# A change to a kernel

A Trainium2 kernel in Tile. Each change is traced through the code before it is run; then its result is given, and at the end why.

## The inputs

From the reference program:

~~~python
kernel_name = 'mk_seq_preln_d1_jaxref_r4_95ad8f'
~~~

The reference program's inputs, by name, type and shape:

~~~text
L0_attn_hidden_states: float32 [1, 2048, 512]
L0_attn_Wq: float32 [512, 512]
L0_attn_Wk: float32 [512, 512]
L0_attn_Wv: float32 [512, 512]
L0_attn_Wb: float32 [512, 8]
L0_attn_conv_q: float32 [512, 4]
L0_attn_conv_k: float32 [512, 4]
L0_attn_conv_v: float32 [512, 4]
L0_attn_norm_w: float32 [64]
L0_attn_Wo: float32 [512, 512]
L0_ffn_gate_w: float32 [16, 512]
L0_ffn_expert_up_w: float32 [16, 704, 512]
L0_ffn_expert_down_w: float32 [16, 512, 352]
L0_ffn_shared_up_w: float32 [1408, 512]
L0_ffn_shared_down_w: float32 [512, 704]
~~~

## The kernel

This version passes the check below. Parts that the changes do not touch are left out, as marked.

~~~python
from contextlib import ExitStack, nullcontext
import numpy as np
import concourse.bass as bass
import concourse.tile as tile
from concourse import mybir
from concourse._compat import with_exitstack
F32 = mybir.dt.float32
F32R = mybir.dt.float32r
I32 = mybir.dt.int32
AF = mybir.ActivationFunctionType
ALU = mybir.AluOpType
AX = mybir.AxisListType
P = 128
T = 2048
D = 512
KC = D // P
H = 8
DH = 64
NTAP = 4
NCHUNK = T // P
TS = 512
CPS = TS // P
NSTEP = T // TS
B = 32
NB = P // B
NE = 16
NG = 4
EPG = NE // NG
TOPG = 2
TOPK = 4
F = 352
NSH = 2
NU = 80
# ... lines 34 to 40 stand in the diff
WUP = KC * 2 * F
WLEN = WUP + 3 * D
def constants():
    i = np.arange(P)[:, None]
    j = np.arange(P)[None, :]
    index = np.where(j < NCHUNK, i + P * j, i)
# ... lines 47 to 49 left out
    row = np.concatenate([before(NG), before(NE), P * np.arange(NCHUNK), P * (2 * np.arange(NCHUNK // 2) + 1),
                          np.arange(NE), 1 + np.arange(TOPK)])
    row = np.broadcast_to(row.astype(np.float32), (P, row.size))
    return np.ascontiguousarray(big), np.ascontiguousarray(row)
def side(*gens):
    live = [[g, 0, n] for g, n in gens]
    while live:
        x = min(live, key=lambda x: (x[1] + 1) / x[2])
        try:
            next(x[0])
# ... lines 60 to 63 left out
def run(*gens):
    for _ in side(*gens):
        pass
def take(g, n):
    for _ in range(n):
        if next(g, run) is run:
            return
        yield
def late(g, n):
    for _ in range(n):
# ... lines 74 to 78 left out
class Router:
    def __init__(self, ctx, tc, bank, cb, crow, lgs, dids):
        self.tc, self.nc, self.bank, self.dids = tc, tc.nc, bank, dids
        nc = tc.nc
        self.keep = ctx.enter_context(tc.tile_pool(name="rkeep", bufs=1, reuse_waits="tile"))
        self.tmp = ctx.enter_context(tc.tile_pool(name="rtmp", bufs=1, reuse_waits="tile"))
        self.ident, self.ustrict, self.ones, index = (cb[:, i, :] for i in range(4))
        self.part = index[:, NCHUNK:NCHUNK + 1]
        keep = self.keep
        cd = keep.tile([P, crow.shape[1]], F32, name="cd")
        nc.sync.dma_start(out=cd, in_=crow)
        rows, o = [], 0
        for n in (NG * NG, NE * NE, NCHUNK, NCHUNK // 2, NE, TOPK):
            rows.append(cd[:, o:o + n])
            o += n
        self.lt_g, self.lt_e, self.c_step, self.c_pair, self.c_e, self.c_k = rows
        self.lgs = lgs
        self.sel = keep.tile([P, NCHUNK, NE], F32, name="sel")
        self.rank = keep.tile([P, NCHUNK, NE], F32, name="rank")
# ... lines 98 to 103 stand in the diff
        nc.vector.tensor_scalar(self.region, self.c_e, float(T), None, ALU.mult)
        self.tok32 = keep.tile([P, NCHUNK], I32, name="tok32")
        nc.vector.tensor_copy(self.tok32, index[:, 0:NCHUNK])
        zero = self.tmp.tile([P, NE * T // P], I32, tag="first", name="zero")
# ... lines 108 to 114 stand in the diff
        nc, ct = self.nc, vals.shape[1]
        full = [P, ct, n, n]
        other = vals.unsqueeze(2).broadcast_to(full)
        own = vals.unsqueeze(3).broadcast_to(full)
        gt = self.tmp.tile(full, F32, tag="first", name="gt")
        nc.vector.tensor_tensor(gt, other, own, ALU.is_gt)
        eq = self.tmp.tile(full, F32, tag="equal", name="eq")
        nc.vector.tensor_tensor(eq, other, own, ALU.is_equal)
        lt = lt.rearrange("p (a b) -> p a b", a=n).unsqueeze(1).broadcast_to(full)
        nc.vector.tensor_tensor(eq, eq, lt, ALU.mult)
        nc.vector.tensor_tensor(gt, gt, eq, ALU.add)
        rank = self.small(name, [ct, n])
        nc.vector.tensor_reduce(rank, gt, AX.X, ALU.add)
        nc.vector.tensor_scalar(rank, rank, keep - 0.5, None, ALU.is_lt)
        return rank
    def which(self, c0, ct):
        k4 = [P, ct, TOPK, NE]
        is_k = self.tmp.tile(k4, F32, tag="is_k", name="is_k")
        self.nc.vector.tensor_tensor(is_k, self.nth[:, c0:c0 + ct, :].unsqueeze(2).broadcast_to(k4),
                                     self.c_k.unsqueeze(1).unsqueeze(3).broadcast_to(k4), ALU.is_equal)
        return is_k
    def route(self, c0, ct):
        nc, tc = self.nc, self.tc
        cc = slice(c0, c0 + ct)
        full = [P, ct, NE]
        lg = self.lgs[:, cc, :]
        lg_g = lg.rearrange("p c (g e) -> p c g e", g=NG)
        def each(v):
            return v.unsqueeze(2).broadcast_to(full)
        mx = self.small("gmx", [ct])
        nc.vector.tensor_reduce(mx, lg, AX.X, ALU.max)
        ex = self.small("gex", [ct, NE])
        nc.vector.tensor_tensor(ex, lg, each(mx), ALU.subtract)
        nc.scalar.activation(ex, ex, AF.Exp)
        gm = self.small("ggm", [ct, NG])
        nc.vector.tensor_reduce(gm, lg_g, AX.X, ALU.max)
        gsel = self.first(gm, NG, TOPG, self.lt_g, "gsel")
        gneg = self.small("gneg", [ct, NG])
        nc.vector.tensor_scalar(gneg, gsel, 1.0, 3e38, ALU.subtract, ALU.mult)
        ml = self.small("gml", [ct, NE])
        ml_g = ml.rearrange("p c (g e) -> p c g e", g=NG)
        nc.vector.tensor_tensor(ml_g, lg_g, gsel.unsqueeze(3).broadcast_to([P, ct, NG, EPG]), ALU.mult)
        nc.vector.tensor_tensor(ml_g, ml_g, gneg.unsqueeze(3).broadcast_to([P, ct, NG, EPG]), ALU.add)
        yield
        s = self.first(ml, NE, TOPK, self.lt_e, "esel")
        sel = self.sel[:, cc, :]
        nc.vector.tensor_copy(sel, s)
        yield
        ps = self.bank("rank")[:, 0:ct * NE].rearrange("p (c e) -> p c e", c=ct)
        for i in range(ct):
            c = c0 + i
            nc.tensor.matmul(ps[:, i, :], self.ustrict, self.sel[:, c, :], start=True, stop=(c == 0))
            if c:
# ... lines 168 to 176 stand in the diff
            dst = self.small("cum", [ct, NE])
            nc.vector.tensor_copy(dst[:, :, 0:step], src[:, :, 0:step])
            nc.vector.tensor_tensor(dst[:, :, step:], src[:, :, step:], src[:, :, 0:NE - step], ALU.add)
            src, step = dst, 2 * step
        nc.vector.tensor_tensor(self.nth[:, cc, :], src, sel, ALU.mult)
        k4 = [P, ct, TOPK, NE]
        is_k = self.which(c0, ct)
        rank = self.rank[:, cc, :]
        nc.vector.tensor_copy(rank, ps)
        pos = self.small("pos", [ct, NE])
        nc.vector.tensor_tensor(pos, rank, self.region.unsqueeze(1).broadcast_to(full), ALU.add)
        by_k = self.tmp.tile(k4, F32, tag="equal", name="by_k")
# ... lines 189 to 205 stand in the diff
        nc.vector.reciprocal(zs, zs)
        nc.vector.tensor_tensor(ex, ex, each(zs), ALU.mult)
        nc.vector.tensor_tensor(ex, ex, sel, ALU.mult)
        ws = self.small("gws", [ct])
        nc.vector.tensor_reduce(ws, ex, AX.X, ALU.add)
        nc.vector.tensor_scalar(ws, ws, 1e-20, None, ALU.add)
        nc.vector.reciprocal(ws, ws)
        nc.vector.tensor_tensor(ex, ex, each(ws), ALU.mult)
        by_k = self.tmp.tile(k4, F32, tag="equal", name="by_k2")
# ... lines 215 to 220 stand in the diff
        nc.tensor.matmul(pt[:, 0:NE], self.ones, self.csum, start=True, stop=True)
        tot = self.small("tot", [NE])
        nc.vector.tensor_copy(tot, pt[:, 0:NE])
        def table(n):
            return self.tmp.tile([P, NE, n], F32, tag="first", name="table")
        def steps(cst, n, name):
            t = table(n)
            nc.vector.tensor_tensor(t, tot.unsqueeze(2).broadcast_to([P, NE, n]),
                                    cst.unsqueeze(1).broadcast_to([P, NE, n]), ALU.is_gt)
            r = self.small(name, [NE])
            nc.vector.tensor_reduce(r, t, AX.X, ALU.add)
            return r
        def before(v, name):
            t = table(NE)
            nc.vector.tensor_tensor(t, self.lt_e.rearrange("p (a b) -> p a b", a=NE),
                                    v.unsqueeze(1).broadcast_to([P, NE, NE]), ALU.mult)
            r = self.small(name, [NE])
            nc.vector.tensor_reduce(r, t, AX.X, ALU.add)
            return r
        def new(name, a, b, op):
# ... lines 241 to 246 left out
        units = steps(self.c_step, NCHUNK, "units")
        pairs = steps(self.c_pair, NCHUNK // 2, "pairs")
# ... lines 249 to 257 left out
        two = new("two", pairs, 2.0, ALU.mult)
        lo = new("ulo", pb, 2.0, ALU.mult)
        hi = new("uhi", lo, two, ALU.add)
# ... lines 261 to 264 left out
        nc.vector.tensor_scalar(a, lo, self.part, None, ALU.is_le)
        b = self.small("ub", [NE])
        nc.vector.tensor_scalar(b, hi, self.part, None, ALU.is_gt)
        nc.vector.tensor_tensor(a, a, b, ALU.mult)
        nc.vector.tensor_scalar(b, own, self.part, None, ALU.is_equal)
        at = new("at", self.c_e, float(T // P), ALU.mult)
        in_pair = new("inp", at, lo, ALU.subtract)
        nc.vector.tensor_scalar(in_pair, in_pair, self.part, None, ALU.add)
        nc.vector.tensor_tensor(in_pair, in_pair, a, ALU.mult)
        alone = new("alone", at, two, ALU.add)
# ... lines 275 to 279 left out
        nc.vector.tensor_reduce(ue, a, AX.X, ALU.add)
        ur = self.small("ur", [1])
        nc.vector.tensor_reduce(ur, in_pair, AX.X, ALU.add)
        ur32 = self.tmp.tile([P, 1], I32, name="ur32")
        nc.vector.tensor_copy(ur32, ur)
        pe = self.bank("ue")
        nc.tensor.matmul(pe[0:1, 0:P], ue, self.ident, start=True, stop=True)
        nc.vector.tensor_copy(self.exp32, pe[0:1, 0:P])
        ids = self.tmp.tile([P, P], I32, tag="ids", name="ids")
        nc.gpsimd.indirect_dma_start(
            out=ids, out_offset=None, in_=self.dids.rearrange("(a b) o -> a (b o)", b=P),
            in_offset=bass.IndirectOffsetOnAxis(ap=ur32, axis=0))
        idf = self.tmp.tile([P, P], F32, tag="idf", name="idf")
        nc.vector.tensor_copy(idf, ids)
        pi = self.bank("ids")
# ... lines 295 to 297 left out
    def places(self):
        nc = self.nc
        pb, pairs, su = self.end
        full = [P, NCHUNK, NE]
# ... lines 302 to 310 left out
        pos = self.tmp.tile(full, F32, tag="first", name="pos")
# ... lines 312 to 316 left out
        place = self.small("placey", [NCHUNK, TOPK])
# ... lines 318 to 324 left out
class Experts:
    LOAD = 3
    NPIECE = 8
    def __init__(self, ctx, tc, bank, router, x1d, x2d, xn2d, xn2td, ys, wexp, wsh, out):
        self.tc, self.nc, self.bank, self.router = tc, tc.nc, bank, router
        self.x1d, self.x2d, self.xn2d, self.xn2td, self.ys = x1d, x2d, xn2d, xn2td, ys
        self.wexp, self.wsh, self.out = wexp, wsh, out
        self.m2 = ctx.enter_context(tc.tile_pool(name="m2", bufs=2, reuse_waits="tile"))
        self.m3 = ctx.enter_context(tc.tile_pool(name="m3", bufs=3, reuse_waits="tile"))
# ... lines 334 to 342 left out
    def weights(self, pool, ups, downs, ahead, src):
# ... lines 344 to 353 left out
        for _ in range(ahead - 1):
# ... lines 355 to 358 left out
        for tag, bufs, n in (("up", ups, WUP), ("down", downs, WLEN - WUP)):
            hi = pool.tile([P, n], F32R, tag=tag + "h", name=tag + "h", bufs=bufs)
            lo = pool.tile([P, n], F32R, tag=tag + "l", name=tag + "l", bufs=bufs)
# ... lines 362 to 373 left out
    def split(self, src, n, name):
        hi = self.m3.tile([P, n, P], F32R, tag=name + "h", name=name + "h")
        lo = self.m3.tile([P, n, P], F32R, tag=name + "l", name=name + "l")
# ... lines 377 to 383 left out
    def up_proj(self, unit, w):
        nc = self.nc
        gu = self.bank("gu", 2).rearrange("p (n f) -> p n f", n=2)[:, :, 0:F]
        for k in range(KC):
            for i, (xp, wp) in enumerate(self.products(unit.x, w, k)):
                for n in range(2):
                    c0 = k * 2 * F + n * F
# ... lines 391 to 413 left out
    def combined(self, c, acc, y):
        nc, r = self.nc, self.router
        for k in range(TOPK):
            yk = self.yk_pool.tile([P, D], F32, tag="yk", name="yk", bufs=6)
            nc.gpsimd.indirect_dma_start(
                out=yk, out_offset=None, in_=self.ys,
                in_offset=bass.IndirectOffsetOnAxis(ap=r.pos32[:, c, k:k + 1], axis=0))
# ... lines 421 to 423 left out
    def pipeline(self, slots):
        units = [(u, n) for n, (_, us) in enumerate(slots) for u in us]
        coming = None
        def fetch(n):
            g = slots[n][0]()
            next(g)
            return n, g
        def on(c):
            got = next(c[1], None)
            if got is not None:
                self.w[c[0]] = got
            return got is not None
        coming = fetch(0)
        while on(coming):
# ... lines 438 to 441 left out
        def load(upto):
            nonlocal loaded
            while loaded < min(upto, N) and units[loaded][1] < self.open:
# ... lines 445 to 449 left out
        for i in range(N + 2):
            n = units[i][1] if i < N else None
            if i < N:
                if coming is not None and n == coming[0]:
                    while on(coming):
# ... lines 455 to 457 left out
                if coming is None and n + 1 < min(self.open, len(slots)):
                    coming = fetch(n + 1)
# ... lines 460 to 471 left out
            if i < N and coming is not None:
                left = 2 if i + 1 < N and units[i + 1][1] == n else 1
                for _ in range(self.NPIECE // left):
                    on(coming)
            yield
class Shared:
    def __init__(self, m, c, last):
        self.m, self.c, self.last = m, c, last
        self.tok = slice(c * P, (c + 1) * P)
    def load(self):
        self.xt = self.m.m3.tile([P, KC, P], F32, tag="xin", name="xt")
        self.m.nc.sync.dma_start(out=self.xt, in_=self.m.xn2td[self.c])
    def enter(self):
        self.x = self.m.split(self.xt, KC, "x")
    def ready(self):
        self.acc = self.m.m3.tile([P, D], F32, tag="acc", name="acc")
        self.m.nc.sync.dma_start(out=self.acc, in_=(self.m.x2d if self.last else self.m.x1d)[self.tok, :])
    def leave(self):
        if self.last:
            self.m.combined(self.c, self.acc, self.y)
        else:
            self.m.nc.vector.tensor_tensor(self.acc, self.acc, self.y, ALU.add)
            self.m.nc.sync.dma_start(out=self.m.x2d[self.tok, :], in_=self.acc)
class Routed:
    def __init__(self, m, u):
        self.m, self.u = m, u
    def load(self):
        m = self.m
        self.xu = m.m3.tile([P, D], F32, tag="xin", name="xu")
        m.nc.gpsimd.indirect_dma_start(
            out=self.xu, out_offset=None, in_=m.xn2d,
            in_offset=bass.IndirectOffsetOnAxis(ap=m.router.idx32[:, self.u:self.u + 1], axis=0))
    def enter(self):
        self.x = self.m.turned(self.xu, KC, "x")
    def ready(self):
        pass
    def leave(self):
        yo = self.m.m2.tile([P, D], F32, tag="yo", name="yo")
        self.m.nc.scalar.copy(yo, self.y)
# ... lines 511 to 517 stand in the diff
    def share(pool, **kinds):
        for kind, (bufs, names) in kinds.items():
            for n in names.split():
                banks[n] = pool, kind, bufs
    def bank(name, n=1):
        pool, kind, bufs = banks[name]
        return pool.tile([P, n * 512], F32, tag=kind, name=name, bufs=bufs)
    psr_scope, psa_scope, psm_scope, psc_scope, psg_scope = (ExitStack() for _ in range(5))
    psr = psr_scope.enter_context(tc.tile_pool(name="psr", bufs=1, space=PSUM))
    share(psr, state=(1, "ks w t s rank"))
# ... lines 528 to 534 stand in the diff
    rec = rec_scope.enter_context(tc.tile_pool(name="rec", bufs=1, side="right", reuse_waits="tile"))
    proj = proj_scope.enter_context(tc.tile_pool(name="proj", bufs=2, side="right", reuse_waits="tile"))
    post = post_scope.enter_context(tc.tile_pool(name="post", bufs=2, reuse_waits="tile"))
    fs = post_scope.enter_context(tc.tile_pool(name="fs", bufs=1, reuse_waits="tile"))
    x_sb = {}
    def load_x(s):
        for c in range(s * CPS, (s + 1) * CPS):
            x_sb[c] = proj.tile([P, D], F32, tag="x", name="x", bufs=CPS + 1)
# ... lines 543 to 549 left out
    nhalf = const.tile([P, H], F32, name="nhalf")
    half = const.tile([P, H], F32, name="half")
    nc.gpsimd.memset(nhalf, -0.5)
    nc.gpsimd.memset(half, 0.5)
    d2 = const.tile([P, NCHUNK, H], F32, name="d2")
    ak = const.tile([P, NCHUNK, H], F32, name="ak")
    lgs = const.tile([P, NCHUNK, NE], F32, name="lgs")
    hist = proj.tile([P, 3, KC, NTAP - 1], F32, name="hist", bufs=1)
    nc.gpsimd.memset(hist, 0.0)
    def halves(src, hi, lo):
        nc.scalar.copy(hi, src)
        nc.vector.tensor_tensor(lo, src, hi.bitcast(F32), ALU.subtract)
    w_parts = {}
    def split_weights(n):
        hi = proj.tile([P, KC, D], F32R, tag="whi", name="whi", bufs=3)
        lo = proj.tile([P, KC, D], F32R, tag="wlo", name="wlo", bufs=3)
        w_parts[n] = hi, lo
        for k in range(KC):
            raw = proj.tile([P, D], F32, tag="q", name="wraw")
# ... lines 569 to 579 stand in the diff
            nc.tensor.transpose(ps[:, k, :], src[:, k * P:(k + 1) * P], ident)
        return ps
    def moments(src, ve, name):
        st = small.tile([P, 6], F32, tag="st", name="st")
        nc.vector.bn_stats(st, src)
        mv = small.tile([P, 2], F32, tag=name, name="mv", bufs=5)
        nc.vector.bn_aggr(mv, st)
        nc.vector.tensor_scalar(ve, mv[:, 1:2], 1e-5, None, ALU.add)
        return mv
    def normed(s):
        for c in range(s * CPS, (s + 1) * CPS):
            ve = small.tile([P, 1], F32, name="ve")
            mv = moments(x_sb[c], ve, "mv")
            rs = small.tile([P, 1], F32, name="rs")
            nc.gpsimd.tensor_tensor(rs, ve, nhalf[:, 0:1], ALU.pow)
            nc.vector.tensor_scalar(x_sb[c], x_sb[c], mv[:, 0:1], rs, ALU.subtract, ALU.mult)
            yield
    xps = {}
    def enter(s):
        xp = xps[s] = proj.tile([P, 2, KC, TS], F32R, tag="xp", name="xp")
        for i in range(CPS):
            tok = slice(i * P, (i + 1) * P)
            halves(turned(x_sb.pop(s * CPS + i), "xt"), xp[:, 0, :, tok], xp[:, 1, :, tok])
# ... lines 603 to 605 left out
    def mixed(s, n, b, dest):
        ps = bank("proj")
        blk = slice(b * P, (b + 1) * P)
        hi, lo = w_parts[n]
        xp = xps[s]
        for k in range(KC):
            for i, (w, part) in enumerate(((hi, 0), (hi, 1), (lo, 0))):
# ... lines 613 to 618 left out
        nc.scalar.copy(raw[:, 0:NTAP - 1], hist[:, n, b, :])
        nc.scalar.copy(hist[:, n, b, :], ps[:, TS - NTAP + 1:])
        nc.scalar.copy(raw[:, NTAP - 1:], ps)
        who = CONV[n][b]
        y = proj.tile([P, TS], F32, tag="y" + who, name="y")
        nc.scalar.activation(y, ps, AF.Identity, scale=taps[:, NTAP - 1:])
        for tap in range(NTAP - 1):
# ... lines 626 to 632 left out
            else:
                nc.gpsimd.tensor_tensor(t, old, w.broadcast_to([P, TS]), ALU.mult)
# ... lines 635 to 639 left out
    def keys(s):
        kfs[s] = post.tile([P, KC, TS], F32, tag="feat", name="kf")
# ... lines 642 to 645 left out
        ps = bank("beta")[:, 0:CPS * 2 * H].rearrange("p (c n) -> p c n", c=CPS)
        xp = xps[s]
        for i in range(CPS):
            tok = slice(i * P, (i + 1) * P)
# ... lines 650 to 656 left out
        lo = small.tile([P, CPS, H], F32, name="blo")
        nc.vector.tensor_copy(lo, ps[:, :, H:2 * H])
        lg = small.tile([P, CPS, H], F32, name="blg")
        nc.vector.tensor_tensor(lg, lo, ps[:, :, 0:H], ALU.add)
# ... lines 661 to 663 left out
    def values(s):
        vfs[s] = post.tile([P, KC, TS], F32, tag="feat", name="vf")
        cc = slice(s * CPS, (s + 1) * CPS)
        for b in range(KC):
            yield from mixed(s, 2, b, vfs[s][:, b, :])
        for b in range(KC):
            q = proj.tile([P, TS], F32, tag="q", name="q")
            yield from mixed(s, 0, b, q)
            nc.sync.dma_start(out=dqf[cc, :, b, :].rearrange("c p t -> p c t"),
                              in_=q.rearrange("p (c t) -> p c t", c=CPS))
            if b == 1:
                for i in range(CPS):
                    turn_values(s, i)
                    if i % 2:
                        yield
    def by_head(t):
        return t.rearrange("p (h d) -> p h d", h=H)
    def turn_values(s, i):
        c = s * CPS + i
        ps = bank("vtok")
# ... lines 684 to 686 left out
        nc.vector.tensor_tensor(by_head(vt), by_head(ps), ak[:, c, :].unsqueeze(2).broadcast_to([P, H, DH]), ALU.mult)
        nc.sync.dma_start(out=dv[c], in_=vt)
    def grams(s):
        y, beta = kfs.pop(s), bl.pop(s)
        for i in range(CPS):
            c = s * CPS + i
            tok = slice(i * P, (i + 1) * P)
            ps = bank("ktok")
            for b in range(KC):
                nc.tensor.transpose(ps[:, b * P:(b + 1) * P], y[:, b, tok], ident)
            kt = post.tile([P, D], F32, name="kt")
            nc.scalar.copy(kt, ps)
            nc.sync.dma_start(out=dk[c], in_=kt)
            nc.sync.dma_start(out=dkf[c], in_=y[:, :, tok])
            sq = post.tile([P, D], F32, name="sq", bufs=1)
            nc.gpsimd.tensor_tensor(sq, kt, kt, ALU.mult)
            ss = small.tile([P, H], F32, name="ss")
            nc.vector.tensor_reduce(ss, by_head(sq), AX.X, ALU.add)
            nc.vector.tensor_scalar(ss, ss, 1e-6, None, ALU.add)
            nc.gpsimd.tensor_tensor(ak[:, c, :], ss, half, ALU.pow)
            a2 = small.tile([P, H], F32, name="a2")
            nc.vector.reciprocal(a2, ss)
            nc.vector.tensor_tensor(d2[:, c, :], a2, beta[:, i, :], ALU.mult)
            nd2 = small.tile([P, H], F32, name="nd2")
            nc.vector.tensor_scalar(nd2, d2[:, c, :], -1.0, None, ALU.mult)
            yield
            tg = post.tile([P, H, P], F32, name="tg", bufs=1)
            for j in range(2):
                r = slice(j * DH, (j + 1) * DH)
                ps = bank("gram").rearrange("p (b t) -> p b t", b=KC)
                for b in range(KC):
                    nc.tensor.matmul(ps[:, b], y[r, b, tok], y[r, b, tok], start=True, stop=True)
                for b in range(KC):
                    h = 2 * b + j
                    nc.scalar.activation(tg[:, h, :], ps[:, b], AF.Identity, scale=nd2[:, h:h + 1])
            nc.sync.dma_start(out=dt[c], in_=tg[0:2 * B, :, 2 * B:4 * B])
            for b in range(NB):
                r = slice(b * B, (b + 1) * B)
                nc.sync.dma_start(out=dg[s, i, :, b].rearrange("h j i -> j h i"), in_=tg[r, :, r])
            for n in range(2):
                r = slice(2 * n * B, (2 * n + 1) * B)
                nc.sync.dma_start(out=dg12[s, n, :, i], in_=tg[r, :, (2 * n + 1) * B:(2 * n + 2) * B])
            yield
    def substitute(s):
        g = fs.tile([P, B, B], F32, tag="g", name="g")
        nc.sync.dma_start(out=g, in_=dg[s].rearrange("c h b j i -> (c h b) j i"))
        X = fs.tile([P, B, B], F32, tag="X", name="X")
        nc.gpsimd.memset(X, 0.0)
        nc.gpsimd.memset(X.rearrange("p i m -> p (i m)")[:, 0:B * B:B + 1], 1.0)
        yield
        for j in range(B - 1):
            n, m = B - 1 - j, j + 1
            tmp = fs.tile([P, 256], F32, name="tmp", bufs=2)
            t = tmp[:, 0:n * m].rearrange("p (i m) -> p i m", i=n)
            nc.vector.tensor_tensor(t, g[:, j, m:].unsqueeze(2).broadcast_to([P, n, m]),
# ... lines 742 to 760 stand in the diff
                              in_=dx[s, :, :, b].rearrange("c h j i -> j c h i"))
        yield
# ... lines 763 to 774 stand in the diff
            yield
            ps = bank("mx").rearrange("p (c h m) -> p c h m", c=2, h=H)
            for cx in range(2):
                for h in range(H):
# ... lines 779 to 798 stand in the diff
        names = "kf", "v", "t", "k"
        if s == 0:
            fetch(0, *names)
        for c in range(s * CPS, (s + 1) * CPS):
            xt = xtw[s % 2][:, c % CPS]
            old, new = S[c % 2], S[(c + 1) % 2]
            kf, v, t, k = (ins.pop((n, c)) for n in names)
            nc.sync.dma_start(out=dst[c], in_=old)
            ps = bank("ks")
            for b in range(KC):
# ... lines 809 to 846 stand in the diff
            with tc.high_priority(offset=AHEAD):
                got = next(g, run)
                if got is run:
                    return
                if got is not None:
                    last[:] = [got]
            yield
    last = []
    def behind(g):
        while True:
            with tc.issue_after(last[0]) if last else nullcontext():
# ... lines 858 to 864 stand in the diff
    nc.sync.dma_start(out=wb_raw, in_=wb.rearrange("(k p) h -> p k h", p=P))
    nc.sync.dma_start(out=cb[:, 1:4, :], in_=cbig[:, 1:4, :])
    def step(s):
        return behind(steps(enter(s), keys(s))), NKEY
    def norm_late(s):
        return late(normed(s), 6), CPS + 6
    def hops(n):
        return first(take(recs, n)), n
    run((normed(0), CPS), (enter(0), CPS))
    run((keys(0), 10), (normed(1), CPS), (split_weights(2), KC))
    run(step(1), (grams(0), NGRAM), (split_weights(0), KC), norm_late(2))
    subs = [substitute(s) for s in range(NSTEP)]
# ... lines 877 to 886 stand in the diff
    proj_scope.close()
    post_scope.close()
    out_scope = ExitStack()
    psc = psc_scope.enter_context(tc.tile_pool(name="psc", bufs=1, space=PSUM))
    share(psc, main=(4, "pgram qtok ot wo xt2 lg pt y"), o=(1, "o"))
    op = out_scope.enter_context(tc.tile_pool(name="op", bufs=2, side="right", reuse_waits="tile"))
# ... lines 893 to 896 left out
    def prepare():
        for j in range(2):
            nc.sync.dma_start(out=nw[j * DH:(j + 1) * DH, :], in_=norm_w.unsqueeze(1))
# ... lines 900 to 909 left out
    def read(k, c, **names):
        for n, (src, bufs) in names.items():
            src = src[c]
            t = op.tile(list(src.shape), F32, tag="i" + n, name=n, bufs=bufs)
            nc.sync.dma_start(out=t, in_=src)
            setattr(k, n, t)
    def scores(c, k):
        k.p = op.tile([P, H, P], F32, name="pg")
        for j in range(2):
            r = slice(j * DH, (j + 1) * DH)
            ps = bank("pgram").rearrange("p (b t) -> p b t", b=KC)
            for b in range(KC):
                nc.tensor.matmul(ps[:, b], k.kf[r, b, :], k.qf[r, b, :], start=True, stop=True)
            nc.scalar.copy(k.p[:, j:H:2, :], ps)
        nc.gpsimd.affine_select(out=k.p, in_=k.p, pattern=[[0, H], [1, P]], compare_op=ALU.is_ge,
                                fill=0.0, base=0, channel_multiplier=-1)
        yield
        ps = bank("qtok")
# ... lines 928 to 932 left out
        nc.vector.tensor_reduce(ss, by_head(sq), AX.X, ALU.add)
# ... lines 934 to 936 left out
    def mix(c, k):
        ps = bank("o")
        for b in range(KC):
            nc.tensor.matmul(ps[:, b * P:(b + 1) * P], k.qf[:, b, :], k.S[:, b, :], start=True, stop=False)
            for j in range(2):
                h = 2 * b + j
                cols = slice(h * DH, (h + 1) * DH)
                nc.tensor.matmul(ps[:, cols], k.p[:, h, :], k.Y[:, cols], start=False, stop=(j == 1))
# ... lines 945 to 949 left out
        nc.vector.tensor_reduce(so, by_head(osq), AX.X, ALU.add)
        se = small.tile([P, H], F32, name="se")
        nc.vector.scalar_tensor_tensor(se, so, 1.0 / DH, k.qq, ALU.mult, ALU.add)
        ro = small.tile([P, H], F32, name="ro")
        nc.gpsimd.tensor_tensor(ro, se, nhalf, ALU.pow)
        k.on = op.tile([P, D], F32, name="on")
        nc.vector.tensor_tensor(by_head(k.on), by_head(ps), ro.unsqueeze(2).broadcast_to([P, H, DH]), ALU.mult)
# ... lines 957 to 963 left out
    def project_out(c, k):
        tok = slice(c * P, (c + 1) * P)
        ps = bank("wo")
# ... lines 967 to 969 left out
                                 start=(b == 0 and i == 0), stop=(b == KC - 1 and i == 2))
            if b % 2:
                yield
        x1 = op.tile([P, D], F32, name="x1", bufs=1)
        nc.vector.tensor_tensor(x1, k.x, ps, ALU.add)
        nc.sync.dma_start(out=x1d[tok, :], in_=x1)
# ... lines 976 to 982 stand in the diff
        yield
    def turn_norm(c, k):
        k.xt = op.tile([P, KC, P], F32, name="xt2")
        nc.scalar.copy(k.xt, turned(k.xn, "xt2"))
        nc.sync.dma_start(out=xn2td[c], in_=k.xt)
    def logits(c, k):
        ps = bank("lg")
        for b in range(KC):
            nc.tensor.matmul(ps[:, 0:NE], k.xt[:, b, :], gate_sb[:, b, :], start=(b == 0), stop=(b == KC - 1))
        nc.vector.tensor_copy(lgs[:, c, :], ps[:, 0:NE])
    psg = psg_scope.enter_context(tc.tile_pool(name="psg", bufs=1, space=PSUM, side="right"))
    share(psg, gu=(1, "gu"))
    router = Router(ctx, tc, bank, cb, crow, lgs, dids)
    ex = Experts(ctx, tc, bank, router, x1d, x2d, xn2d, xn2td, ys, wexp, wsh, out)
# ... lines 997 to 999 left out
    slots = [(lambda: ex.weights(shw, 1, 1, 2, wsh[0]), [Shared(ex, c, False) for c in range(NCHUNK)])]
    single = 2 * NPAIR
    for n in range(NPAIR):
        slots.append((lambda u=2 * n: ex.expert_weights(wts[0], u), [Routed(ex, 2 * n), Routed(ex, 2 * n + 1)]))
        if n % 2:
            slots.append((lambda u=single: ex.expert_weights(wts[0], u), [Routed(ex, single)]))
            single += 1
    slots.append((lambda: ex.weights(wts[0], 2, 3, 5, wsh[1]), [Shared(ex, c, True) for c in range(NCHUNK)]))
    pipe = ex.pipeline(slots)
    NUNIT, NROUTE = 8, 4
    def units(n):
        while ex.begun <= n:
            next(pipe)
            yield
    chunks = {}
    def ready(c):
        if c < NCHUNK:
            chunks[c] = Chunk()
            read(chunks[c], c, qf=(dqf, 3), kf=(dkf, 2))
    routes = []
    def iteration(i):
        ready(i + 1)
        get = [chunks.get(i - n) for n in range(5)]
        if get[0]:
            read(get[0], i, S=(dst, 2), Y=(dy, 2))
            yield from scores(i, get[0])
        if get[4]:
            logits(i - 4, chunks.pop(i - 4))
            yield
        if get[2]:
            turn_out(i - 2, get[2])
            yield
        if get[1]:
            yield from mix(i - 1, get[1])
        if get[2]:
            yield from project_out(i - 2, get[2])
        if get[3]:
            turn_norm(i - 3, get[3])
            yield
# ... lines 1039 to 1054 stand in the diff
    psc_scope.close()
    psg_scope.close()
    psr_scope.close()
    pse = ctx.enter_context(tc.tile_pool(name="pse", bufs=1, space=PSUM))
# ... lines 1059 to 1064 stand in the diff
    wts.append(ctx.enter_context(tc.tile_pool(name="wts", bufs=2, side="right", reuse_waits="tile")))
    ex.open = len(slots)
    run((units(NCHUNK + 2), 64))
    sh_scope.close()
    ex.yk_pool = ctx.enter_context(tc.tile_pool(name="yk", bufs=6, reuse_waits="tile"))
    run((units(NCHUNK + 2 * NPAIR), 64))
    run((router.places(), 6), (units(NCHUNK + 2 * NPAIR + 8), 6 * NUNIT))
    for _ in pipe:
# ... lines 1073 to 1079 left out
def kernel(**inputs):
# ... lines 1081 to 1100 left out
    scratch = {
        "dkf": (NCHUNK, P, KC, P),
        "dqf": (NCHUNK, P, KC, P),
        "dk": (NCHUNK, P, D),
        "dv": (NCHUNK, P, D),
        "dt": (NCHUNK, 2 * B, H, 2 * B),
        "dst": (NCHUNK, P, KC, P),
        "dy": (NCHUNK, P, D),
# ... lines 1109 to 1114 stand in the diff
        "x1d": (T, D),
        "x2d": (T, D),
        "xn2d": (T, D),
        "xn2td": (NCHUNK, P, KC, P),
    }
    types = {"dids": I32}
# ... lines 1121 to 1123 left out
    args += [nc.dram_tensor(k, v, types.get(k, F32), kind="Internal").ap() for k, v in scratch.items()]
# ... lines 1125 to 1129 left out
~~~

## The check

Each version is built for the chip and then run in the instruction-level simulator with its race detector on. The run must end, and the outputs must be finite and agree with the reference within bounds. A version can fail by a data race, a semaphore race, a deadlock, NaN or inf, wrong values, a read of memory that it has not written, or a refusal by the build. The simulator fills memory that was never written with NaN and refuses most reads of bytes that still belong to an earlier tile. Tile gives a tile its slot at its first write; tiles of one tag take their slots in the order in which the code first writes them, while other ready work may be reordered; a deadlock over slots is found when the kernel is built. The race detector takes semaphore waits and drains, with what follows from them, as order. Queue order serves between TensorE's matmuls and transposes, except in the row-tile case below; on another engine it does not order a compute instruction's write after an earlier compute instruction's read, whatever the distance. It also counts as data races, when nothing orders them, two engines on one PSUM bank and 32-partition quadrant, reads included; two matmuls from different row tiles of one tiling mode into one bank and quadrant; and two Pool instructions in which different Q7 cores both read or both write the same 16 partitions, the cores being counted from each operand's start partition. A wait on an engine's compute instruction covers its earlier compute instructions. Most reads of SBUF or PSUM bytes last written under another tensor's name are refused, padding included.

## Change 1, to the kernel above

~~~diff
--- before.py
+++ after.py
@@ -34,7 +34,7 @@
 NPAIR = 32
 NSLOT = NPAIR + NU - 2 * NPAIR
 CONV = "gvag", "gvvv", "gvav"
-ROUTES = (0, 4), (4, 4), (8, 4), (12, 3), (15, 1)
+ROUTES = *((c, 2) for c in range(0, 14, 2)), (14, 1), (15, 1)
 HELD = 8
 LASTU = 7
 AHEAD = 300
@@ -98,6 +98,7 @@
         self.nth = keep.tile([P, NCHUNK, NE], F32, name="nth")
         self.cwk = keep.tile([P, NCHUNK, TOPK], F32, name="cwk")
         self.pos32 = keep.tile([P, NCHUNK, TOPK], I32, name="pos32")
+        self.place32 = keep.tile([P, NCHUNK, TOPK], I32, name="place32")
         self.idx32 = keep.tile([P, P], I32, name="idx32")
         self.exp32 = keep.tile([1, P], I32, name="exp32")
         self.region = keep.tile([P, NE], F32, name="region")
@@ -108,7 +109,8 @@
         nc.gpsimd.memset(zero, 0)
         nc.sync.dma_start(out=dids.rearrange("(p n) o -> p (n o)", p=P), in_=zero)
         self.csum = None
-        self.scattered = 0
+        self.placed = []
+        self.scattered = False
     def small(self, name, shape):
         return self.tmp.tile([P] + list(shape), F32, tag=name, name=name, bufs=2)
     def first(self, vals, n, keep, lt, name):
@@ -168,9 +170,9 @@
                 nc.tensor.matmul(ps[:, i, :], self.ones, self.csum, start=False, stop=True)
             new = self.tmp.tile([P, NE], F32, tag="csum", name="csum", bufs=3)
             if c:
-                nc.gpsimd.tensor_tensor(new, self.csum, self.sel[:, c, :], ALU.add)
+                nc.vector.tensor_tensor(new, self.csum, self.sel[:, c, :], ALU.add)
             else:
-                nc.gpsimd.tensor_copy(new, self.sel[:, c, :])
+                nc.vector.tensor_copy(new, self.sel[:, c, :])
             self.csum = new
         src, step = sel, 1
         while step < NE:
@@ -189,17 +191,8 @@
         nc.vector.tensor_tensor(by_k, is_k, pos.unsqueeze(2).broadcast_to(k4), ALU.mult)
         place = self.small("place", [ct, TOPK])
         nc.vector.tensor_reduce(place, by_k, AX.X, ALU.add)
-        p32 = self.tmp.tile([P, ct, TOPK], I32, tag="p32", name="p32", bufs=2)
-        nc.vector.tensor_copy(p32, place)
-        for i in range(ct):
-            for k in range(TOPK):
-                ins = nc.gpsimd.indirect_dma_start(
-                    out=self.dids, out_offset=bass.IndirectOffsetOnAxis(ap=p32[:, i, k:k + 1], axis=0),
-                    in_=self.tok32[:, c0 + i:c0 + i + 1], in_offset=None)
-                if self.scattered:
-                    tc.declare_no_dep(ins.ins, group="scatter", reason="places are unique")
-                tc.add_to_no_dep_group("scatter", ins.ins)
-                self.scattered += 1
+        nc.vector.tensor_copy(self.place32[:, cc, :], place)
+        self.placed += range(c0, c0 + ct)
         yield
         zs = self.small("gzs", [ct])
         nc.vector.tensor_reduce(zs, ex, AX.X, ALU.add)
@@ -215,6 +208,18 @@
         nc.vector.tensor_tensor(by_k, is_k, ex.unsqueeze(2).broadcast_to(k4), ALU.mult)
         nc.vector.tensor_reduce(self.cwk[:, cc, :], by_k, AX.X, ALU.add)
         yield
+    def scatter(self):
+        if not self.placed:
+            return
+        c = self.placed.pop(0)
+        for k in range(TOPK):
+            ins = self.nc.gpsimd.indirect_dma_start(
+                out=self.dids, out_offset=bass.IndirectOffsetOnAxis(ap=self.place32[:, c, k:k + 1], axis=0),
+                in_=self.tok32[:, c:c + 1], in_offset=None)
+            if self.scattered:
+                self.tc.declare_no_dep(ins.ins, group="scatter", reason="places are unique")
+            self.tc.add_to_no_dep_group("scatter", ins.ins)
+            self.scattered = True
     def dispatch(self):
         nc = self.nc
         pt = self.bank("total")
@@ -511,7 +516,7 @@
         self.m.nc.scalar.dma_start(out=self.m.ys[self.u * P:(self.u + 1) * P, :], in_=yo)
 @with_exitstack
 def block(ctx: ExitStack, tc: tile.TileContext, x, wqkv, conv, wb, norm_w, wo, gate, wexp, wsh, cbig, crow,
-          dkf, dqf, dk, dv, dt, dst, dy, dg, dx, dxs, dg12, dids, ys, x1d, x2d, xn2d, xn2td, out):
+          dkf, dqf, dk, dv, dt, dst, dy, dg, dx, dxs, dxw, dg12, dids, ys, x1d, x2d, xn2d, xn2td, out):
     nc = tc.nc
     PSUM = bass.MemoryType.PSUM
     banks = {}
@@ -528,7 +533,7 @@
     psa = psa_scope.enter_context(tc.tile_pool(name="psa", bufs=1, space=PSUM))
     share(psa, main=(4, "xt proj beta"), gram=(2, "ktok vtok gram"))
     psm = psm_scope.enter_context(tc.tile_pool(name="psm", bufs=1, space=PSUM, side="right"))
-    share(psm, merge=(1, "mf mx"))
+    share(psm, merge=(1, "mf mx mz"))
     const = ctx.enter_context(tc.tile_pool(name="const", bufs=1))
     small = ctx.enter_context(tc.tile_pool(name="small", bufs=3))
     rec_scope, post_scope, proj_scope = ExitStack(), ExitStack(), ExitStack()
@@ -569,11 +574,14 @@
             nc.sync.dma_start(out=raw, in_=wqkv[n, k * P:(k + 1) * P, :])
             halves(raw, hi[:, k, :], lo[:, k, :])
             yield
+    lo, hi = slice(0, DH), slice(DH, P)
     xtw = []
     for n in range(2):
         t = (fs, rec)[n].tile([P, CPS, H, 2 * B], F32, name=f"xtw{n}")
         nc.gpsimd.memset(t, 0.0)
         xtw.append(t)
+    xu = fs.tile([P, 2, H, DH], F32, name="xu")
+    nc.gpsimd.memset(xu, 0.0)
     def turned(src, name):
         ps = bank(name).rearrange("p (k t) -> p k t", k=KC)
         for k in range(KC):
@@ -742,19 +750,12 @@
                                     X[:, j, 0:m].unsqueeze(1).broadcast_to([P, n, m]), ALU.mult)
             nc.vector.tensor_tensor(X[:, m:, 0:m], X[:, m:, 0:m], t, ALU.add)
             yield
-        xt = fs.tile([P, B, B], F32, tag="xsc", name="xt")
-        nc.scalar.copy(xt, X.rearrange("p i j -> p j i"))
-        nc.sync.dma_start(out=dx[s].rearrange("c h b j i -> (c h b) j i"), in_=xt)
+        nc.scalar.copy(g, X.rearrange("p i j -> p j i"))
+        nc.sync.dma_start(out=dx[s].rearrange("c h b j i -> (c h b) j i"), in_=g)
         nc.sync.dma_start(out=dxs[s].rearrange("c h b j i -> (c h b) j i"), in_=X)
         yield
     def merge(s):
         w = xtw[s % 2]
-        xsc = fs.tile([P, CPS, H, B], F32, tag="xsc", name="xsc")
-        g12 = fs.tile([P, CPS, H, B], F32, name="g12")
-        for n in range(2):
-            r = slice(2 * n * B, (2 * n + 1) * B)
-            nc.sync.dma_start(out=xsc[r], in_=dxs[s, :, :, 2 * n].rearrange("c h j i -> j c h i"))
-            nc.sync.dma_start(out=g12[r], in_=dg12[s, n])
         for b in range(NB):
             o = b % 2 * B
             nc.sync.dma_start(out=w[b * B:(b + 1) * B, :, :, o:o + B],
@@ -763,12 +764,24 @@
         upper = [slice(2 * n * B, (2 * n + 1) * B) for n in range(2)]
         lower = [slice((2 * n + 1) * B, (2 * n + 2) * B) for n in range(2)]
         for i in range(0, CPS, 2):
+            g12 = fs.tile([P, 2, H, B], F32, name="g12")
+            for n in range(2):
+                r = slice(2 * n * B, (2 * n + 1) * B)
+                nc.sync.dma_start(out=g12[r], in_=dg12[s, n, :, i:i + 2])
+            for b in range(3):
+                o = b % 2 * B
+                nc.sync.dma_start(out=xu[b * B:(b + 1) * B, :, :, o:o + B],
+                                  in_=dxs[s, i:i + 2, :, b].rearrange("c h j i -> j c h i"))
+            nt = {}
+            for c in range(i, i + 2):
+                nt[c] = fs.tile([DH, H, DH], F32, tag="nt", name="nt", bufs=2)
+                nc.sync.dma_start(out=nt[c], in_=dt[s * CPS + c])
             ps = bank("mf").rearrange("p (c h m) -> p c h m", c=2, h=H)
-            f = fs.tile([P, 2, H, B], F32, name="f")
+            f = fs.tile([P, 2, H, B], F32, tag="f", name="f")
             for cx in range(2):
                 for h in range(H):
                     for a, b in zip(upper, lower):
-                        nc.tensor.matmul(ps[b, cx, h, :], g12[a, i + cx, h, :], xsc[a, i + cx, h, :],
+                        nc.tensor.matmul(ps[b, cx, h, :], g12[a, cx, h, :], xu[a, cx, h, 0:B],
                                          start=True, stop=True)
             for b in lower:
                 nc.scalar.copy(f[b], ps[b])
@@ -779,20 +792,37 @@
                     for a, b in zip(upper, lower):
                         nc.tensor.matmul(ps[a, cx, h, :], f[b, cx, h, :], w[b, i + cx, h, B:2 * B],
                                          start=True, stop=True)
+                    b = lower[0]
+                    nc.tensor.matmul(ps[b, cx, h, :], w[b, i + cx, h, B:2 * B], f[b, cx, h, :],
+                                     start=True, stop=True)
             for a in upper:
                 nc.scalar.copy(w[a, i:i + 2, :, B:2 * B], ps[a])
-            yield
+            nc.scalar.copy(xu[lower[0], :, :, 0:B], ps[lower[0]])
+            yield
+            for c in range(i, i + 2):
+                ps = bank("mz").rearrange("p (h m) -> p h m", h=H)
+                for h in range(H):
+                    nc.tensor.matmul(ps[hi, h, :], nt[c][:, h, :], xu[lo, c - i, h, :], start=True, stop=True)
+                z = fs.tile([P, H, DH], F32, tag="f", name="z")
+                nc.scalar.copy(z[hi], ps[hi])
+                yield
+                ps = bank("mz").rearrange("p (h m) -> p h m", h=H)
+                for h in range(H):
+                    nc.tensor.matmul(ps[lo, h, :], z[hi, h, :], w[hi, c, h, :], start=True, stop=True)
+                nc.scalar.copy(z[lo], ps[lo])
+                nc.sync.dma_start(out=dxw[s * CPS + c, lo], in_=z[lo])
+                nc.sync.dma_start(out=dxw[s * CPS + c, hi], in_=w[hi, c])
+                yield
     S = []
     for n in range(2):
         t = rec.tile([P, KC, P], F32, name=f"S{n}")
         nc.gpsimd.memset(t, 0.0)
         S.append(t)
-    lo, hi = slice(0, DH), slice(DH, P)
     ins = {}
     def fetch(c, *names):
         if c < NCHUNK:
             for n in names:
-                src = {"kf": dkf, "v": dv, "t": dt, "k": dk}[n][c]
+                src = {"kf": dkf, "v": dv, "t": dxw, "k": dk}[n][c]
                 t = ins[n, c] = rec.tile(list(src.shape), F32, name=n)
                 nc.sync.dma_start(out=t, in_=src)
     def recur(s):
@@ -809,38 +839,25 @@
                 mm = nc.tensor.matmul(ps[:, b * P:(b + 1) * P], kf[:, b, :], old[:, b, :], start=True, stop=True)
             R = rec.tile([P, D], F32, name="R")
             nc.vector.tensor_tensor(R, v, ps, ALU.subtract)
-            fetch(c + 1, "kf")
+            fetch(c + 1, "kf", "v")
             yield mm.ins
             Y = rec.tile([P, D], F32, name="Y", bufs=2)
-            def solve(r):
-                ps = bank("w")
-                for h in range(H):
-                    cols = slice(h * DH, (h + 1) * DH)
-                    mm = nc.tensor.matmul(ps[r, cols], xt[r, h, :], R[r, cols], start=True, stop=True)
-                nc.vector.tensor_tensor(by_head(Y[r]), by_head(ps[r]),
-                                        d2[r, c, :].unsqueeze(2).broadcast_to([DH, H, DH]), ALU.mult)
-                return mm.ins, ps
-            mm, ps = solve(lo)
-            W = v[lo]
-            nc.scalar.copy(W, ps[lo])
-            yield mm
-            ps = bank("t")
+            ps = bank("w")
             for h in range(H):
                 cols = slice(h * DH, (h + 1) * DH)
-                mm = nc.tensor.matmul(ps[hi, cols], t[:, h, :], W[:, cols], start=True, stop=True)
-            nc.vector.tensor_tensor(R[hi], R[hi], ps[hi], ALU.add)
-            fetch(c + 1, "t", "v")
+                nc.tensor.matmul(ps[lo, cols], xt[lo, h, :], R[lo, cols], start=True, stop=True)
+                mm = nc.tensor.matmul(ps[hi, cols], t[:, h, :], R[:, cols], start=True, stop=True)
+            nc.vector.tensor_tensor(by_head(Y), by_head(ps), d2[:, c, :].unsqueeze(2).broadcast_to([P, H, DH]),
+                                    ALU.mult)
+            nc.sync.dma_start(out=dy[c], in_=Y)
             yield mm.ins
-            mm, _ = solve(hi)
-            nc.sync.dma_start(out=dy[c], in_=Y)
-            yield mm
             ps = bank("s").rearrange("p (b t) -> p b t", b=KC)
             for b in range(KC):
                 cols = slice(b * P, (b + 1) * P)
                 mm = nc.tensor.matmul(ps[:, b, :], k[:, cols], Y[:, cols], start=True, stop=True)
             for r in (lo, hi):
                 nc.vector.tensor_tensor(new[r, :, r], old[r, :, r], ps[r, :, r], ALU.add)
-            fetch(c + 1, "k")
+            fetch(c + 1, "t", "k")
             yield mm.ins
     def first(g):
         while True:
@@ -858,7 +875,7 @@
                 if next(g, run) is run:
                     return
             yield
-    NREC, NKEY, NVAL, NGRAM, NSUB, NMERGE = 5 * CPS, CPS + 10, 18, 2 * CPS, 33, 5
+    NREC, NKEY, NVAL, NGRAM, NSUB, NMERGE = 3 * CPS, CPS + 10, 18, 2 * CPS, 33, 13
     for _ in split_weights(1):
         pass
     nc.sync.dma_start(out=conv_sb, in_=conv)
@@ -877,10 +894,10 @@
     recs = steps(*(recur(s) for s in range(NSTEP)))
     run((behind(values(0)), NVAL), (grams(1), NGRAM), (first(subs[0]), NSUB))
     run(step(2), (first(merge(0)), NMERGE), (first(take(subs[1], 17)), 17), norm_late(3))
-    run((behind(values(1)), NVAL), (behind(grams(2)), NGRAM), hops(12), (first(subs[1]), 16))
-    run(step(3), (first(merge(1)), NMERGE + 1), hops(10), (first(take(subs[2], 25)), 25))
-    run((behind(values(2)), NVAL), (behind(grams(3)), NGRAM), (first(subs[2]), 8), hops(14))
-    run((behind(values(3)), NVAL), (first(merge(2)), 16), (first(subs[3]), NSUB), hops(14))
+    run((behind(values(1)), NVAL), (behind(grams(2)), NGRAM), hops(8), (first(subs[1]), 16))
+    run(step(3), (first(merge(1)), 3 * NMERGE), hops(7), (first(take(subs[2], 25)), 25))
+    run((behind(values(2)), NVAL), (behind(grams(3)), NGRAM), (first(subs[2]), 8), hops(7))
+    run((behind(values(3)), NVAL), (first(merge(2)), 5 * NMERGE), (first(subs[3]), NSUB), hops(9))
     psa_scope.close()
     run((first(merge(3)), NMERGE))
     psm_scope.close()
@@ -976,7 +993,7 @@
         ve = small.tile([P, 1], F32, name="ve2")
         mv = moments(x1, ve, "mv2")
         rs = small.tile([P, 1], F32, name="rs2")
-        nc.gpsimd.tensor_tensor(rs, ve, nhalf[:, 0:1], ALU.pow)
+        k.power = nc.gpsimd.tensor_tensor(rs, ve, nhalf[:, 0:1], ALU.pow).ins
         k.xn = op.tile([P, D], F32, name="xn2")
         nc.vector.tensor_scalar(k.xn, x1, mv[:, 0:1], rs, ALU.subtract, ALU.mult)
         nc.sync.dma_start(out=xn2d[tok, :], in_=k.xn)
@@ -1039,16 +1056,20 @@
         for c, n in ROUTES:
             if i - 4 == c + n - 1:
                 routes.append(router.route(c, n))
-        if routes:
-            if next(routes[0], run) is run:
-                routes.pop(0)
-            yield
+        for _ in range(2):
+            if routes:
+                if next(routes[0], run) is run:
+                    routes.pop(0)
+                yield
+        with tc.issue_after(get[2].power) if get[2] else nullcontext():
+            router.scatter()
+        yield
     ready(0)
     run((prepare(), 5))
     for i in range(NCHUNK + 4):
         fill = [(behind(iteration(i)), 11)]
         if i < 8:
-            fill.append(hops(4))
+            fill.append(hops(2))
         if i >= NCHUNK + 4 - HELD:
             fill.append((behind(units(i - NCHUNK - 4 + HELD)), NUNIT))
         run(*fill)
@@ -1059,6 +1080,8 @@
     share(pse, all=(4, "pt y rank total ue ids"), gu=(2, "gu"))
     for r in routes:
         run((r, NROUTE), (units(LASTU), 2 * NUNIT))
+    while router.placed:
+        router.scatter()
     router.dispatch()
     out_scope.close()
     rec_scope.close()
@@ -1109,6 +1132,7 @@
         "dg": (NSTEP, CPS, H, NB, B, B),
         "dx": (NSTEP, CPS, H, NB, B, B),
         "dxs": (NSTEP, CPS, H, NB, B, B),
+        "dxw": (NCHUNK, P, H, 2 * B),
         "dg12": (NSTEP, 2, B, CPS, H, B),
         "dids": (NE * T, 1),
         "ys": (NU * P, D),
~~~

### Trace

1. Hunks in order.
- `ROUTES` becomes seven pairs plus `(14, 1), (15, 1)`.
- `Router` gains `place32`, and `placed` and `scattered` change.
- The `csum` add and copy move from Pool to VectorE.
- The scatters leave `route` for `scatter()`, one chunk per call.
- `block` gains `dxw`, and the single `merge` PSUM bank also serves "mz".
- `lo, hi` move up, and `xu` (4096 B) is added to `fs`.
- `substitute` writes its transpose into `g`.
- `merge` loads per pair, adds `nt`, `z` and two "mz" products, and writes `dxw`.
- `recur` drops from five yields to three, and `t` is now read from `dxw`.
- Hop counts, `power`, the router loop in `iteration`, the leftover scatter loop and the scratch dict change to suit.

2. Algebra of `recur`. The old code took W = X_lo·R_lo, added tᵀW to R_hi, then applied X_hi. The new upper half needs X_hi·tᵀ·X_lo·R_lo + X_hi·R_hi, so `t[:, h, :]` must hold (X_hi tᵀ X_lo)ᵀ on `lo` and X_hiᵀ on `hi`. In `merge`, `ps[hi]` = ntᵀ·xu[lo] = tᵀX_lo. Then `ps[lo]` = z[hi]ᵀ·w[hi] = (tᵀX_lo)ᵀ·X_hiᵀ, which is the wanted block. `dxw[.., hi]` receives `w[hi, c]` = X_hiᵀ. The values match.

3. Is `xu[lo]` the whole 64×64 inverse? Block 0 goes to rows 0-31, columns 0-31. Block 1 goes to rows 32-63, columns 32-63 (o=32). Rows 0-31, columns 32-63 stay zero from the memset. Rows 32-63, columns 0-31 come from `nc.scalar.copy(xu[lower[0], :, :, 0:B], ps[lower[0]])`, where ps = w[b, B:2B]ᵀ·f[b] = X1·f. The upper result is fᵀ·X1ᵀ, its transpose, so the two agree. Block 2 serves only the "mf" product. Every byte read has a writer under the name `xu`.

4. PSUM row tiles. In "mx", quadrant 0 is written from row tile 32, quadrant 2 from row tile 96, and the new quadrant 1 from row tile 32. No quadrant sees two row tiles. In "w", quadrants 0-1 come from a K=64 tile and quadrants 2-3 from the K=128 product. The Trainium skill's PSUM page says `first_mm` clears only the quadrants written, and nothing accumulates here in any case. First "mz": rows 0-63 into partitions 64-127; second: the reverse, in a fresh tile of the single slot after `scalar.copy(z[hi], ps[hi])`. Each is 8·64 = 512 fp32, one bank, and only written halves are read.

5. Slots in `merge`. `f` is 2·8·32·4 = 2048 B, and `z` 8·64·4 = 2048 B under the same tag. `z` first writes after `f`'s last readers, the "mx" matmuls. The second `z` waits for the first one's DMA to `dxw`. `nt` has two slots for two tiles per pair. `g12` for i=2 waits for the "mf" matmuls of i=0. Every wait points to earlier code, so no cycle forms.

6. `substitute`: `nc.scalar.copy(g, ...)` overwrites `g` after VectorE's last read `g[:, j, m:]`. Tile places that write-after-read wait. The shape [P, 32, 32] is unchanged.

7. `fs` space: `xu` +4096, `nt` +4096, `xsc` −4096, `g12` −2048, in all +2048 B. The total cannot be formed, because pool lines are left out. Router temporaries shrink: `gt` goes from 4096 to 2048 B.

8. Are the `dxw` reads traced after the writes? `merge` yields 1 + 2·(2 + 4) = 13 times, matching NMERGE. `recur` yields three times per chunk.
- After `hops(8)`, chunk 2 has two yields done. In the next run `hops(7)` reaches 15. `fetch(4, "t")` sits in overall hop 12, the fourth of seven, at 0.57; `merge(1)` ends at 13/39 = 0.33.
- After 22 hops chunk 7 has one yield done. In the last run `fetch(8, "t")` is hop 2 of 9, at 0.222; `merge(2)` takes its 13th step at 13/65 = 0.2. Chunk 8's store comes at its fifth step.
- `merge(3)` runs alone before chunk 12's fetch, which lies in hop 36.

9. Moved `fetch(c + 1, "kf", "v")`: chunk 7's first hop is the seventh of 7, at 1.0, and reads `dv[8]`. `turn_values(2, 0)` comes about step 13 of 18, at 0.72, so it is traced first. The single `v` slot is free, since its only reader is now the subtract into `R`.

10. `merge(2)` rewrites `xtw[0]` while chunk 7 is current; chunks 0-3 finished long before. Chunks 10 and 11 read `xtw[0]` after `post_scope.close()`. In the earlier version 50 hops of five ended after chunk 9, so both of those chunks read it past the close too; the new 31 hops leave slightly less. The exposure does not grow.

11. Hop total: 31 + 8·2 = 47, against 48 yields. The missing work is chunk 15's state update. Its only consumer would be chunk 16, which does not exist. `dy[15]` is stored before yield 47 and `dst[15]` before yield 46; iterations 8 and later read chunks 8-15 after that. The unread `k` is harmless.

12. Router pacing. Each route needs five `next` calls. Iterations 5 to 19 give 30 calls, so six routes finish, and the other three run in `for r in routes`. The "rank" tile is filled and copied out inside one step, so closing `psr` cuts no tile. The single `state` slot is shared with `recur`, but the rank chain depends only on earlier chunks.

13. Scatters: `place32[:, cc, :]` is written before `placed` grows, and `tok32` is persistent. The first scatter keeps its order after the zero DMA, and later ones drop only the group's mutual edges, as `declare_no_dep(... group="scatter")` did. `while router.placed` empties the list before `dispatch` reads `dids`.

14. `get[2].power` is set by `project_out(i - 2, ...)` earlier in the same iteration. The edge goes from later Pool work to earlier Pool work, and no yield lies inside the `with`. Moving the `csum` ops to VectorE leaves both operands in SBUF from partition 0.

15. Names: `dxw` stands after `dxs` in both the signature and the dict. The DMA shapes are [32, 2, 8, 32] for `g12` and `xu`, and [64, 8, 64] for `nt` and both `dxw` halves.

16. No fault was found. The riskiest access is the `t` fetch for chunk 8 from `dxw`; `(first(merge(2)), 5 * NMERGE)` closes it, 0.2 before 0.222. What remains is SBUF space that cannot be summed. The forecast is a pass.

Verdict before the run: it passes the check (chance of passing: 80 in 100).

### Result

The version passed the check.

## Why change 1 passed

A near version produced NaN or inf:

~~~text
NonfiniteError: dxw has 65536 nan elements, 100%
~~~

From that version to this one:

~~~diff
--- before.py
+++ after.py
@@ -851,5 +851,4 @@
                                     ALU.mult)
             nc.sync.dma_start(out=dy[c], in_=Y)
-            fetch(c + 1, "t")
             yield mm.ins
             ps = bank("s").rearrange("p (b t) -> p b t", b=KC)
@@ -859,5 +858,5 @@
             for r in (lo, hi):
                 nc.vector.tensor_tensor(new[r, :, r], old[r, :, r], ps[r, :, r], ALU.add)
-            fetch(c + 1, "k")
+            fetch(c + 1, "t", "k")
             yield mm.ins
     def first(g):
@@ -898,5 +897,5 @@
     run((behind(values(1)), NVAL), (behind(grams(2)), NGRAM), hops(8), (first(subs[1]), 16))
     run(step(3), (first(merge(1)), 3 * NMERGE), hops(7), (first(take(subs[2], 25)), 25))
-    run((behind(values(2)), NVAL), (behind(grams(3)), NGRAM), (first(subs[2]), 8), hops(8))
+    run((behind(values(2)), NVAL), (behind(grams(3)), NGRAM), (first(subs[2]), 8), hops(7))
     run((behind(values(3)), NVAL), (first(merge(2)), 5 * NMERGE), (first(subs[3]), NSUB), hops(9))
     psa_scope.close()
~~~

It holds because every fetch of `t` is traced after the `merge` that stores its chunk of `dxw`. Tile draws a read-after-write edge only to a write already traced. The tightest case is chunk 8, whose producer `merge(2)` starts in the last of the four hop runs.

In this version 8 + 7 + 7 = 22 hops come first, which ends at chunk 7's first yield. `fetch(c + 1, "t", "k")` sits in the third step, so chunk 8's `t` is read in hop 24. That is the second of `hops(9)`, at 2/9 = 0.222. `merge(2)` stores `dxw[8]` in its fifth step, at 5/65 = 0.077.

The near version had `fetch(c + 1, "t")` in the second step, and 8 + 7 + 8 = 23 hops. Hop 23 is chunk 7's second step, so the read was traced in the run before `merge(2)`. The message fits: 65536 = 128 · 8 · 64 is one whole chunk, all NaN. It gives no chunk index; chunk 8 is the likely one. By the same count, either edit alone would put the read at 1/9 = 0.111, after the store (not run).

On a chip. No chip run of this version is shown, and a pass in the simulator leaves that open.

The trace in hindsight. Step 8 decided it: "`fetch(8, "t")` is hop 2 of 9, at 0.222" recounts exactly, and its bound of 0.2 is the end of `merge(2)`; the store itself comes at 5/65 = 0.077. Step 16 named the same access that broke in the near version. Step 9's "about step 13 of 18" rests on left-out lines of `mixed`. Step 10 rested on the earlier kernel also reading `xtw[0]` after `post_scope.close()`, and step 7 could not form the space total; the pass settles both for the build and the simulator.

To carry over. When a scratch tensor's producer and consumer are generators interleaved by step counts, recount for each chunk whether the fetch is traced after the store, every time a fetch moves to another step or a hop count changes.
